# A change to a kernel

A Trainium2 kernel in raw Bass. Each change is traced through the code before it is run; then its result is given, and at the end why.

## The inputs

The reference program's inputs, by name, type and shape:

~~~text
x: float32 [8, 512, 256]
ctx_1024: float32 [8, 1024, 256]
L0_xattn_cos: float32 [1024, 32]
L0_xattn_sin: float32 [1024, 32]
L0_xattn_ln_lat_g: float32 [256]
L0_xattn_ln_lat_b: float32 [256]
L0_xattn_ln_ctx_g: float32 [256]
L0_xattn_ln_ctx_b: float32 [256]
L0_xattn_Wq: float32 [256, 1024]
L0_xattn_Wkv: float32 [256, 2048]
L0_xattn_Wo: float32 [1024, 256]
L0_xattn_bo: float32 [256]
L0_ffn_shared_up: float32 [1, 256, 1024]
L0_ffn_shared_down: float32 [1, 1024, 256]
L0_ffn_routed_up: float32 [8, 256, 1024]
L0_ffn_routed_down: float32 [8, 1024, 256]
L0_ffn_router_w: float32 [256, 8]
~~~

## The kernel

This version passes the check below. Parts that the changes do not touch are left out, as marked.

~~~python
from contextlib import ExitStack
from dataclasses import dataclass
import math
import concourse.bass as bass
from concourse import mybir
F32 = mybir.dt.float32
F32R = mybir.dt.float32r
I32 = mybir.dt.int32
ALU = mybir.AluOpType
ACT = mybir.ActivationFunctionType
AX = mybir.AxisListType
P = 128
# ... lines 13 to 19 left out
        self.S = ctx.shape[1]
# ... lines 21 to 39 left out
def prepare(nc, sh, es, mem, x, ctx_in, cos, sin, lat_g, lat_b, ctx_g, ctx_b, Wq, Wkv, Wo, wpack, keep):
    KD, KT, QT, PAIRS, D, N = sh.KD, sh.KT, sh.QT, sh.PAIRS, sh.D, sh.N
# ... lines 42 to 44 left out
    def sb(name, shape, at=None, dt=F32):
# ... lines 46 to 57 left out
    AT = dict(k_two=0, k_rope=2048, x_raw=4096, probs=7168, k_two_split=13312, o=15360, o6=18432, x_all=25088, v1=30224,
              whole=32272, xn_T=33296, den_sb=34320)
# ... lines 60 to 69 left out
    w_two = sb("w_two", [P, 2, 2, KD, P], AT["whole"], F32R)
    xn = sb("xn0", [P, QT, D], AT["xn_T"])
# ... lines 72 to 77 left out
    tp = [mem.enter_context(nc.psum_tensor(f"tp{i}", [P, 4, P], F32)) for i in range(8)]
# ... lines 79 to 82 left out
    s_hi, s_lo = sem("s_hi"), sem("s_lo")
# ... lines 84 to 104 left out
    def sync(sp):
# ... lines 106 to 110 left out
        with nc.allow_non_contiguous_dma(reason="four vectors of 256 values"):
            for n, ap in enumerate((ctx_g, ctx_b, lat_g, lat_b)):
# ... lines 113 to 117 left out
        to = wpack.rearrange("c p n -> p c n")
        sp.wait_ge(s_lo, KD)
# ... lines 120 to 126 left out
        to = wpack.rearrange("c p n -> p c n")
# ... lines 128 to 147 left out
    def vector(v):
# ... lines 149 to 156 left out
        def apply(dst, src):
            for t in range(QT):
                last = v.tensor_scalar(dst[:, t], src[:, t], xmv[:, t, 0:1], xr[:, t:t + 1], ALU.subtract, ALU.mult)
# ... lines 160 to 174 left out
        for t in BY_DVE:
            v.tensor_scalar(ctx[:, t], ctx[:, t], mv[:, t, 0:1], r[:, t:t + 1], ALU.subtract, ALU.mult).then_inc(s_cnormv, 1)
        for k in range(KD):
            v.wait_ge(s_hi, k + 1)
            v.tensor_tensor(w_all[:, :, :, 1, k], raw[:, 0:2, :, k], w_all[:, :, :, 0, k].bitcast(F32), ALU.subtract).then_inc(s_lo, 1)
# ... lines 180 to 184 left out
        for h in range(2):
# ... lines 186 to 189 left out
            v.tensor_tensor(ctxs[h][:, 1], full[h], ctxs[h][:, 0].bitcast(F32), ALU.subtract).then_inc(s_clo, 1)
# ... lines 191 to 195 left out
    def vector_wv(v):
        for k in range(KD):
            v.wait_ge(s_wvhi, k + 1)
            v.tensor_tensor(wv_part(1, k), wv_whole(k), wv_part(0, k).bitcast(F32), ALU.subtract).then_inc(s_wvlo, 1)
    def vector_rest(v, n, m):
        for i, (whole, high, low) in enumerate(rest_parts()):
            if n <= i < m:
                v.wait_ge(s_hirest, i + 1)
                v.tensor_tensor(low, whole, high.bitcast(F32), ALU.subtract).then_inc(s_lorest, 1)
    def vector_x(v):
        v.wait_ge(s_xrstd, 2)
        for t in range(QT):
            last = v.tensor_scalar(xt[:, t], xn[:, t], xmv[:, t, 0:1], xr[:, t:t + 1], ALU.subtract, ALU.mult)
        last.then_inc(s_xnorm, 1)
    def vector_lats(v):
        v.wait_ge(s_xfull, KD)
        v.tensor_tensor(lats[:, 1], xfull[:], lats[:, 0].bitcast(F32), ALU.subtract).then_inc(s_lats, 1)
    def tensor(pe):
# ... lines 214 to 226 left out
        pe.wait_ge(s_lo, KD)
# ... lines 228 to 237 left out
    def scalar(act):
        for n, ap in enumerate((cos, sin)):
# ... lines 240 to 271 left out
    def scalar_rest(act, n, m):
        for i, (whole, high, low) in enumerate(rest_parts()):
            if n <= i < m:
                act.wait_ge(s_wrest, 32)
                act.activation(high, whole, ACT.Copy).then_inc(s_hirest, 1)
# ... lines 277 to 284 left out
def attention(nc, sh, es, mem, prep, x, ctx_in, bo, router_w, wpack, ctxT, latT, start, xn_d, xnT, xs, den_d, rden_d, keep, e_less):
    KD, KT, QT, PAIRS, D, B, N, S, HD, E = sh.KD, sh.KT, sh.QT, sh.PAIRS, sh.D, sh.B, sh.N, sh.S, sh.HD, sh.E
# ... lines 287 to 296 left out
    LAST = B - 1
# ... lines 298 to 308 left out
    STAGED = [(p, kind, n) for p in range(PAIRS) for _, kind, n in PLAN[p] if kind in "cxt"]
    STAGED_LAST = [(p, kind, n) for p in range(PAIRS) for _, kind, n in PLAN_LAST[p] if kind in "cxt"]
    assert len(STAGED) == 8 and len(STAGED_LAST) == 2
    NORMS = 5
# ... lines 313 to 318 left out
    def last(b):
        return isinstance(b, int) and b == LAST
    def plan(b, p):
        return PLAN_LAST[p] if last(b) else PLAN[p]
    def plan_before(b, p):
        return PLAN[PAIRS - 1] if p == 0 else plan(b, p - 1)
    def before(b, p, count, whole):
        if isinstance(b, int) and b >= LAST:
            return LAST * whole + FIRST + sum(count(u) for u in PLAN_LAST[:p if b == LAST else PAIRS])
        return b * whole + (FIRST + sum(count(u) for u in PLAN[:p]))
# ... lines 329 to 332 left out
    def act_before(b, p, i=0):
        extra = by_act(plan(b, p)[:i]) if p < PAIRS and i else 0
        return before(b, p, by_act, BATCH_ACT) + extra
    def nth(b, p, kind, n=0):
        return [u[1:] for u in plan(b, p)].index((kind, n))
    def has(b, p, kind):
        return any(u[1] == kind for u in plan(b, p))
    def y_before(b, p):
        return b * len(Y_SLOT) + sum(q < p for q in Y_SLOT)
    def stage_no(b, kind, n):
        return [u[1:] for u in (STAGED_LAST if last(b) else STAGED)].index((kind, n))
    def result_norm(b):
        return LAST * NORMS + 1 if last(b) else b * NORMS + NORMS
# ... lines 346 to 359 left out
    x_all = sb("x_all", [P, 2 * QT * D + QT * DW])
# ... lines 361 to 363 left out
    stage_all = sb("stage", [P, 2, 2, N], F32R)
    stage = [stage_all[:, i] for i in range(2)]
    v1 = sb("v_nat1", [P, KT, 2 * P])
    v_nat = [v0, v1]
    whole_all = sb("whole", [P, 2, N])
    whole = [whole_all[:, i] for i in range(2)]
    xn_T = sb("xn_T", [P, KD, N])
    sizes = dict(wv=math.prod(wv.shape[1:]), ctx_all=math.prod(ctx_all.shape[1:]), lats=math.prod(lats.shape[1:]),
                 w_all=math.prod(w_all.shape[1:]), tabs=2 * S, wo=PAIRS * D, k_two=2 * S, k_rope=S, ctx_raw=QT * D, x_raw=QT * D,
                 v0=KT * 2 * P, probs=PROBS * 2 * N, k_split=4 * S, o=PAIRS * N, q_all=5 * N, sums=6 * N, x_all=2 * QT * D + QT * DW,
                 stage=4 * N, v1=KT * 2 * P, whole=2 * N, xn_T=KD * N)
# ... lines 375 to 378 left out
    n_mv = [sb(f"n_mv{i}", [P, QT, 2]) for i in range(NORMS)]
    n_all = [sb(f"n_{what}", [P, NORMS, QT]) for what in ("var", "rstd", "shift")]
    n_var, n_rstd, n_shift = ([t[:, i] for i in range(NORMS)] for t in n_all)
# ... lines 382 to 408 left out
    s_projout = sem("s_projout")
# ... lines 410 to 432 left out
    s_nshift, s_normed = sem("s_nshift"), sem("s_normed")
    s_craw, s_xraw = sem("s_craw"), sem("s_xraw")
    s_lo = sem("s_stagelo")
# ... lines 436 to 442 left out
    s_rstep, s_rmax, s_rexp = sem("s_rstep"), sem("s_rmax"), sem("s_rexp")
    s_tri, s_choice, s_rpass = sem("s_tri"), sem("s_choice"), sem("s_rpass")
    s_rboth, s_rps, s_rrank, s_rscat = sem("s_rboth"), sem("s_rps"), sem("s_rrank"), sem("s_rscat")
# ... lines 446 to 450 left out
        with nc.Fori(0, LAST, engines=[eng.engine], hint_back_edge=True) as b:
# ... lines 452 to 455 left out
    def sync(sp, shared_weights, first_rows):
# ... lines 457 to 471 left out
        for i in range(2):
            sp.sem_inc(s_stage[i], 16)
        sp.sem_inc(s_dena, 16)
        sp.sem_inc(s_denc, 16)
        sp.sem_inc(s_rden, 32)
        def store_norm(to, n, normed):
            if isinstance(to, int):
                sp.wait_ge(s_normed, normed)
# ... lines 480 to 482 left out
        def store_stage(b, kind, n, at):
# ... lines 484 to 490 left out
            sp.wait_ge(s_lo, (LAST if isinstance(b, int) and b == B else b) * len(STAGED) + at + 1)
            sp.dma_start(to, stage[i].bitcast(F32)).then_inc(s_stage[i], 16)
# ... lines 493 to 510 left out
        for i in range(2):
            sp.wait_ge(s_projout, FIRST_USES.index(("k", i, 1)) + 1)
# ... lines 513 to 518 left out
        def slot(b, p):
            def stores(place):
                for at, kind, n in plan(b, p):
                    if kind in "cxt" and at == place:
                        store_stage(b, kind, n, stage_no(b, kind, n))
            if has(b, p, "k"):
                sp.wait_ge(s_projout, act_before(b, p, 1))
                exchange()
            if p == 0:
                sp.wait_ge(*prep["wout"])
                sp.wait_ge(s_yev, y_before(b, 0) + 1)
                sp.dma_start(x_in, x[b].rearrange("(p t) d -> p t d", p=P)).then_inc(s_xin, 16)
            if p == PAIRS - 3 and not last(b):
                for i in range(2):
                    sp.wait_ge(s_stage[i], 16 * (4 * b + 2))
                load_ctx((b + 1) % B, 0)
            spread_den(b * PAIRS + (p + 1))
            if p == PAIRS - 3:
                if not last(b):
                    sp.wait_ge(s_proj, uses_before(b, p) + nth(b, p, "v") + 1)
                    for i in range(2):
                        sp.wait_ge(s_stage[i], 16 * (4 * b + 4))
                    load_ctx((b + 1) % B, 1)
                store_norm(LAST - 1 if last(b) else (b + (B - 1)) % B, b + 1, result_norm(b))
            for place in (1, 2):
                stores(place)
            if p == 2 and not last(b):
                sp.wait_ge(s_proj, uses_before(b, p) + nth(b, p, "c", 1) + 1)
                load_ctx_raw((b + 1) % B, 1)
            if p == PAIRS - 2 and not last(b):
                load_ctx_raw((b + 2) % B, 0)
                load_x_raw((b + 2) % B)
            spread_rden(b * PAIRS + (p + 1))
            if not last(b) or p < HALF:
                sp.wait_ge(s_proj, uses_before(b, p) + nth(b, p, "q") + 1)
                load_w((p + 4) % PAIRS, p % 2)
            if p == PAIRS - 3:
                if not last(b):
                    load_lat((b + 1) % B)
                else:
                    sp.wait_ge(s_proj, uses_before(b, p) + nth(b, p, "q") + 1)
                    shared_weights()
            if last(b) and p == PAIRS - 2:
                sp.wait_ge(s_rope, B * PAIRS)
                first_rows()
        batches(sp, slot)
        def finish():
            store_norm(LAST, B + 1, LAST * NORMS + 2)
            for k in range(KD):
                store_stage(B, "t", k, 2 + k)
        return finish
    def gpsimd(pool):
        prep["gpsimd"](pool)
        def number(dst, pattern, base, per_partition):
            return pool.iota(dst, pattern=pattern, base=base, channel_multiplier=per_partition, allow_small_or_imprecise_dtypes=True)
        spare = xs[sh.SPARE * sh.U:].rearrange("(p t) d -> p t d", p=P)
        pool.wait_ge(prep["const"], 1)
        pool.dma_start(spare, keep["zero"][:].unsqueeze(1).broadcast_to((P, sh.ZERO, DW))).then_inc(s_zero, 16)
        pool.memset(neg_half[:], -0.5)
        pool.memset(tri[:], 1.0).then_inc(s_tri, 1)
        pool.memset(lg, 0.0)
        pool.memset(r_keep[:, :, 0], 0.0)
        pool.memset(r_keep[:, :, 1:], 1.0)
        number(e_less[:], [[1, E]], -E, 0)
        number(region[:], [[sh.REG * sh.U, E]], sh.LEAD * sh.U, 0)
        number(r_next[:, 2:], [[sh.REG * sh.U, E - 2]], (sh.LEAD + 2 * sh.REG) * sh.U, 0)
        number(r_next[:, 0:2], [[sh.REG * sh.U, 2]], sh.LEAD * sh.U - 2 * N, 0)
        pool.wait_ge(s_tri, 1)
        pool.affine_select(out=tri[:], in_=tri[:], compare_op=ALU.is_gt, fill=0.0, base=0, pattern=[[1, P]], channel_multiplier=-1)
        pool.memset(p_sum[1], 1.0)
        pool.memset(u_sb[0], 0.0)
        pool.memset(rden[:], 1.0)
        pool.memset(o[:, HALF:PAIRS - 2], 0.0)
        prep["gpsimd_low"](pool)
        pool.memset(v1[:, STEPS - 2:], 0.0).then_inc(s_zeroed, 1)
        pool.wait_ge(prep["lorest"], 3 * KD)
        pool.memset(probs[:, STEPS - 2 - PROBS:], 0.0).then_inc(s_zeroed, 1)
        pool.wait_ge(*prep["wout"])
        for i in range(2):
            pool.wait_ge(s_w[i], 16)
        pool.memset(x_all[:, QT * D:], 0.0).then_inc(s_zeroed, 1)
        pool.wait_ge(s_zeroed, 3)
        number(xn_rows[:, :, D], [[1, QT]], 1 - 3 * N, QT)
# ... lines 602 to 611 stand in the diff
            ins.then_inc(s_rstep, 1)
            pool.wait_ge(s_rstep, b * META_STEPS + step[0])
            pool.sem_inc(s_rpass, 1)
        def label_rows(b):
            step[0] = 0
            then(b, pool.tensor_scalar(xn_rows[:, :, D], xn_rows[:, :, D], float(N), None, ALU.add))
            pool.wait_ge(s_rboth, b + 1)
            pool.sem_inc(s_rpass, 1)
            then(b, pool.tensor_scalar(xn_rows[:, :, D + 1], r_best[0], float(E), None, ALU.add))
        def finish_labels(b):
            pool.wait_ge(s_rtot, b + 1)
            then(b, pool.tensor_tensor(xn_rows[:, :, D + 2], r_less[:, :, E], r_rtot, ALU.mult))
            pool.tensor_tensor(xn_rows[:, :, D + 3], r_rtot, xn_rows[:, :, D + 2], ALU.subtract).then_inc(s_rmeta, 1)
            assert step[0] == META_STEPS, step[0]
            pool.wait_ge(s_rmeta, b + 1)
            pool.sem_inc(s_rpass, 1)
            pool.wait_ge(s_ridx, b + 1)
            pool.sem_inc(s_rpass, 1)
        def scatter_rows(*tiles):
            for t in tiles:
                for n in range(2):
# ... lines 633 to 641 stand in the diff
            elif p < NORMS:
                rstd(p, b * NORMS + (p + 1))
            if p == 2:
                label_rows(b)
            if p == 3:
                finish_labels(b)
                scatter_rows(0, 1)
            if p == 4:
                scatter_rows(2, 3)
        batches(pool, slot)
        def last_rstd():
            rstd(NORMS - 1, LAST * NORMS + 2)
        def zeroed():
            pool.wait_ge(s_zero, 16)
        return dict(last_rstd=last_rstd, zeroed=zeroed)
    def tensor(pe):
        pe.sem_inc(s_pv, PROBS - 2)
        pe.sem_inc(s_phase, FIRST)
        def products(out, stationary, moving):
            n = 0
            for k in range(KD):
                for a, m in ((0, 0), (0, 1), (1, 0)):
                    last = pe.matmul(out, stationary(a, k), moving(m, k), start=n == 0, stop=n == 3 * KD - 1)
                    n += 1
            return last
        def project(i, to, which, rows):
            products(proj[to][:], lambda a, k: w[i][:, which, a, k],
                     lambda m, k: rows[:, m, k]).then_inc(s_proj, 1)
        def project_v(duo, vbank, to):
            for t in range(2):
                tile = slice((2 * (vbank % 2) + t) * P, (2 * (vbank % 2) + t + 1) * P)
                last = products(proj[to][:, 256 * t:256 * t + 256], lambda a, k: ctxs[vbank // 2][:, a, k, tile],
                                lambda m, k: wv[:, duo, m, k])
            last.then_inc(s_proj, 1)
        def score(i, j):
            for n, (a, m) in enumerate(((0, 0), (0, 1), (1, 0))):
                for head in range(2):
                    own = slice(64 * head, 64 * head + 64)
                    last = pe.matmul(scores[j % 2][:, head], k_split[i][own, a, j * P:(j + 1) * P],
                                     q_split[i][own, m], start=n == 0, stop=n == 2)
            last.then_inc(s_scores, 1)
        def halves(g):
            return slice(64 * g, 64 * g + 64)
        def project_out(y, to):
            pairs, i = ((0, HALF) if y < 2 else (HALF, PAIRS)), y % 2
            for p in range(*pairs):
                for t in range(2):
                    last = pe.matmul(proj[to][:, 256 * t:256 * t + 256], o[:, p, (2 * i + t) * P:(2 * i + t + 1) * P],
                                     wo[:, p], start=p == pairs[0] and t == 0, stop=p == pairs[1] - 1, skip_group_check=True)
            last.then_inc(s_proj, 1)
        def out_by_columns(y):
            pairs, i = ((0, HALF) if y < 2 else (HALF, PAIRS)), y % 2
            for p in range(*pairs):
                for t in range(2):
                    for c in range(2):
                        at = (2 * i + t) * P + 64 * c
                        last = pe.matmul(proj[0][halves(c), 256 * t:256 * t + 256], o[:, p, at:at + 64], wo[:, p],
                                         start=p == pairs[0] and t == 0, stop=p == pairs[1] - 1, skip_group_check=True)
            last.then_inc(s_proj, 1)
        def queries(i, phase):
            n = 0
            for k in range(KD):
                for a, m in ((0, 0), (0, 1), (1, 0)):
                    for g in range(2):
                        to = g ^ phase
                        last = pe.matmul(proj[to][:, 0:256], w[i][halves(g), 1, a, k], lats[halves(g), m, k, 256 * to:256 * to + 256],
                                         start=phase == 0 and n == 0, stop=phase == 1 and n == 3 * KD - 1, skip_group_check=True)
                    n += 1
            last.then_inc((s_phase, s_proj)[phase], 1)
        def keys(i, phase):
            n = 0
            for k in range(KD):
                for a, m in ((0, 0), (0, 1), (1, 0)):
                    for g in range(2):
                        to = g ^ phase
                        last = pe.matmul(proj[to], w[i][halves(g), 0, a, k], ctxs[to][halves(g), m, k],
                                         start=phase == 0 and n == 0, stop=phase == 1 and n == 3 * KD - 1, skip_group_check=True)
                    n += 1
            last.then_inc((s_phase, s_proj)[phase], 1)
        def values(duo, part, phase):
# ... lines 722 to 734 left out
        for at, (kind, i, n) in enumerate(FIRST_USES):
            if at >= 2:
                pe.wait_ge(s_projout, at - 1)
# ... lines 738 to 752 left out
        def transpose_rows(src, k, to, normed):
            pe.wait_ge(s_normed, normed)
# ... lines 755 to 757 left out
        def transpose_halves(src, k, normed, at):
            pe.wait_ge(s_normed, normed)
            pe.sem_inc(s_phase, 1)
# ... lines 761 to 764 left out
        def route(copied, to):
            pe.wait_ge(s_projout, copied)
            for t in range(QT):
                for k in range(KD):
                    last = pe.matmul(to[:, t * E:(t + 1) * E], xn_T[:, k, t * P:(t + 1) * P], rw[:, k],
                                     start=k == 0, stop=k == KD - 1)
            last.then_inc(s_lg, 1)
        def route_by_columns(copied, to):
            pe.wait_ge(s_projout, copied)
            for t in range(QT):
                for k in range(KD):
                    for c in range(2):
                        at = t * P + 64 * c
                        last = pe.matmul(to[halves(c), t * E:(t + 1) * E], xn_T[:, k, at:at + 64], rw[:, k],
                                         start=t == 0 and k == 0, stop=k == KD - 1, skip_group_check=True)
            last.then_inc(s_lg, 1)
        def rank_by_columns(to):
            chosen = r_both[:].rearrange("p t e -> p (t e)")
            for c in range(2):
                for n, m in enumerate((tri[:, halves(c)], ones[:, 0:64])):
# ... lines 785 to 792 left out
        def slot(b, p):
# ... lines 794 to 801 left out
            def banks_free(i):
                pe.wait_ge(s_projout, act_before(b, p, i))
                if i == 0 and any(kind == "y" for _, kind, _ in plan_before(b, p)):
                    pe.wait_ge(s_yev, y_before(b, p) + 1)
            def first_phase_done(kind):
                pe.wait_ge(s_phase, act_before(b, p, nth(b, p, kind) + 1))
            def rows():
                for i, (at, kind, n) in enumerate(plan(b, p)):
                    if kind not in "cxt":
# ... lines 811 to 814 left out
                    if kind == "c":
                        transpose_halves(ctx_raw, n % 2, b * NORMS + (1 if n < 2 else 4), half)
                    elif kind == "x":
                        transpose_halves(x_raw, n, b * NORMS + 3, half)
# ... lines 819 to 826 left out
            def weigh_two(j):
                pe.wait_ge(s_clip, b * (PAIRS * STEPS) + (G + j + 4))
                if j == 0:
                    pe.wait_ge(s_projout, act_before(b, p))
# ... lines 831 to 881 left out
            if p == PAIRS - 1:
                pe.wait_ge(s_dencp, b * PAIRS + (p + 2))
                route_by_columns(act_before(b, p, nth(b, p, "t", 1) + 1), sum_ps[:, before_p % 2])
# ... lines 885 to 908 left out
        def last_out():
            for i in range(2):
                pe.wait_ge(s_projout, act_before(B, 0))
# ... lines 912 to 914 left out
        def last_rows():
            for k in range(KD):
                pe.wait_ge(s_yev, y_before(B, 0) + 1 + k + 1)
                transpose_rows(xn, k, k, LAST * NORMS + 2)
        def last_route():
            route(act_before(B, 0) + KD, proj[0])
        return dict(sums=last_sums, out=last_out, rows=last_rows, route=last_route)
    def scalar(act, split_weights):
        act.sem_inc(s_exp, 2)
        act.sem_inc(s_u, 1)
        act.sem_inc(s_dencp, 1)
        act.sem_inc(s_lgout, 1)
        def exponentiate(j):
            act.activation(probs[:, j % PROBS], scores[j % 2][:], ACT.Exp, scale=float(HD) ** -0.5).then_inc(s_exp, 1)
        def copy_k(half, src, to=kT):
            act.activation(to[:, 512 * half:512 * half + 512], proj[src][:], ACT.Copy).then_inc(s_projout, 1)
        both = proj_all[:].rearrange("p h n -> p (h n)")
        def copy_q(i, src):
            act.activation(q_split[i][:, 0], proj[src][:], ACT.Copy).then_inc(s_qhi, 1)
            act.activation(qT[:], proj[src][:], ACT.Copy).then_inc(s_projout, 1)
        def copy_queries(i):
            src = proj_all[:, :, 0:N // 2]
            act.activation(q_split[i][:, 0].rearrange("p (h n) -> p h n", h=2), src, ACT.Copy).then_inc(s_qhi, 1)
            act.activation(qT[:].rearrange("p (h n) -> p h n", h=2), src, ACT.Copy).then_inc(s_projout, 1)
        def copy_v(i, vbank, src):
            act.activation(v_nat[i][:, 2 * vbank:2 * vbank + 2].rearrange("p t n -> p (t n)"),
                           proj[src][:], ACT.Copy).then_inc(s_projout, 1)
        def copy_keys():
            act.activation(kT, both, ACT.Copy).then_inc(s_projout, 1)
        def copy_values_of(i, part):
            act.activation(v_nat[i][:, 4 * part:4 * part + 4].rearrange("p t n -> p (t n)"), both, ACT.Copy).then_inc(s_projout, 1)
# ... lines 946 to 948 left out
        for at, (kind, i, n) in enumerate(FIRST_USES):
# ... lines 950 to 973 left out
        def to_stage(kind, n, src, at, before):
# ... lines 975 to 978 left out
            if kind == "t":
                act.activation(like(xn_T[:, n]), src, ACT.Copy)
                act.activation(like(stage[i][:, 0]), src, ACT.Copy).then_inc(s_projout, 1)
            else:
                m, k = (0, n % 2) if kind == "c" else (2, n)
                how = dict(bias=gb[:, m + 1, k:k + 1], scale=gb[:, m, k:k + 1])
                act.activation(like(whole[i]), src, ACT.Identity, **how)
                act.activation(like(stage[i][:, 0]), src, ACT.Identity, **how).then_inc(s_projout, 1)
        def normalize(dst, src, i, n):
# ... lines 988 to 990 left out
            last.then_inc(s_normed, 1)
# ... lines 992 to 997 left out
        def slot(b, p):
# ... lines 999 to 1008 left out
            def evict(kinds, only=None):
                for i, (place, kind, n) in enumerate(plan(b, p)):
# ... lines 1011 to 1020 left out
                    elif kind in "cxt":
                        if p == 1:
                            act.wait_ge(*prep["wout"])
                        at = stage_no(b, kind, n)
# ... lines 1025 to 1036 left out
            evict("cxt", 1)
# ... lines 1038 to 1040 left out
            evict("cxt", 2)
# ... lines 1042 to 1067 left out
            if p == NORMS - 1 or p < NORMS and not last(b):
                if p == NORMS - 1:
                    act.wait_ge(s_rscat, SCATTERED * b + SCATTERED)
                    act.wait_ge(s_proj, uses_before(b, 0))
                count = result_norm(b) if p == NORMS - 1 else b * NORMS + (p + 1)
# ... lines 1073 to 1082 left out
        def last_norm():
            act.wait_ge(s_xnout, 16)
            act.wait_ge(s_proj, uses_before(B, 0))
            normalize(xn, x_out, NORMS - 1, LAST * NORMS + 2)
# ... lines 1087 to 1093 left out
    def vector(v, split_weights):
        v.sem_inc(s_add, PROBS)
        v.sem_inc(s_clip, 2)
        v.sem_inc(s_o, 1)
        v.sem_inc(s_yev, 1)
# ... lines 1099 to 1107 left out
        def low_k(i):
            v.tensor_tensor(k_split[i][:, 1], k_rope[:], k_split[i][:, 0].bitcast(F32), ALU.subtract).then_inc(s_klo, 1)
        def low_q(i):
            v.tensor_tensor(q_split[i][:, 1], qT[:], q_split[i][:, 0].bitcast(F32), ALU.subtract).then_inc(s_qlo, 1)
# ... lines 1112 to 1115 left out
        v.wait_ge(s_projout, FIRST_USES.index(("k", 0, 1)) + 1)
# ... lines 1117 to 1126 left out
        v.wait_ge(s_projout, FIRST_USES.index(("q", 0, 0)) + 1)
        low_q(0)
        prep["vector_rest"](v, 3, 3 * KD)
        v.wait_ge(s_projout, FIRST_USES.index(("k", 1, 1)) + 1)
# ... lines 1131 to 1152 left out
        def low_stage(kind, n, at, copied):
            v.wait_ge(s_projout, copied)
            src = xn_T[:, n] if kind == "t" else whole[at % 2]
            v.tensor_tensor(stage[at % 2][:, 1], src, stage[at % 2][:, 0].bitcast(F32), ALU.subtract).then_inc(s_lo, 1)
        def add_norm(m, normed):
            v.wait_ge(s_normed, normed)
# ... lines 1159 to 1172 left out
        def first_choice(b):
# ... lines 1174 to 1177 left out
            then(b, v.tensor_tensor(less, lg, over_e(r_mx), ALU.subtract))
# ... lines 1179 to 1188 left out
            then(b, v.tensor_reduce(r_best[1], r_tmp[:], AX.X, ALU.min))
            then(b, v.tensor_tensor(r_sel[1][:], over_e(r_best[1]), e_bc, ALU.is_equal))
            v.tensor_tensor(r_both[:], r_sel[0][:], r_sel[1][:], ALU.add).then_inc(s_rboth, 1)
        def positions(b):
            v.wait_ge(s_rrank, b + 1)
            then(b, v.tensor_tensor_scan(r_run[:].rearrange("p e t -> p (e t)"), keep, r_count[:].rearrange("p e t -> p (e t)"), 0.0, ALU.mult, ALU.add))
            v.tensor_copy(r_next, r_run[:, :, QT])
            then(b, v.tensor_tensor(r_pos[:], r_rank[:], r_run[:, :, 0:QT].rearrange("p e t -> p t e"), ALU.add))
        def indices(b):
            then(b, v.tensor_tensor(r_sel_all[:], r_sel_all[:], r_pos[:].unsqueeze(1).broadcast_to((P, 2, QT, E)), ALU.mult))
            then(b, v.tensor_reduce(r_posf, r_sel_all[:], AX.X, ALU.add))
            v.tensor_copy(r_idx_all[:], r_posf).then_inc(s_ridx, 1)
            v.wait_ge(s_rexp, b + 1)
            then(b, v.tensor_reduce(r_tot, r_less[:, :, 0:E], AX.X, ALU.add))
            v.reciprocal(r_rtot, r_tot).then_inc(s_rtot, 1)
            assert step[0] == CHOICE_STEPS, step[0]
        def slot(b, p):
            n, G = b * PAIRS, p * STEPS
            def clip(j):
                v.wait_ge(s_exp, b * (PAIRS * STEPS) + (G + j + 4))
                clip_two(j)
            def next_moments():
                if p in (0, 3):
                    v.wait_ge(s_craw, 32 * b + (16 if p == 0 else 32))
                elif p == 1:
                    v.wait_ge(s_xraw, 16 * b + 16)
                elif p == 2:
                    v.wait_ge(s_normed, b * NORMS + 2)
                else:
                    v.wait_ge(s_yev, y_before(b, p) + 1)
                moments((ctx_raw, x_raw, x_raw, ctx_raw, x_out)[p], p, result_norm(b) if p == NORMS - 1 else b * NORMS + (p + 1))
            def add_up(j):
                g = b * (PAIRS * STEPS) + (G + j + 1)
                to = p_sum[p % 2]
                v.wait_ge(s_clip, g + 2)
                if j == 1:
                    v.wait_ge(s_dencp, n + (p + 1))
                    v.tensor_tensor(to, probs[:, 0], probs[:, 1], ALU.add).then_inc(s_add, 2)
                else:
                    v.wait_ge(s_add, g - 1 + PROBS)
                    v.tensor_tensor(to, to, probs[:, j % PROBS], ALU.add).then_inc(s_add, 1)
            def multiply_out():
                q = (p - 2) % PAIRS
                v.wait_ge(s_rden, 32 * PAIRS * b + 32 * (p + 1))
                v.wait_ge(s_u, n + (p + 1))
                if q == 0:
                    v.wait_ge(s_proj, uses_before(b, 0))
                if q == HALF:
                    v.wait_ge(s_proj, uses_before(b, 3))
                v.tensor_tensor(o[:, q], u_sb[p % 2], rden[:], ALU.mult).then_inc(s_o, 1)
            if not (last(b) and p == PAIRS - 1):
                v.wait_ge(s_projout, act_before(b, p))
                low_q((p + 1) % 2)
            if p == 0:
                first_choice(b)
            if p == 2:
                second_choice(b)
            if p == 3:
                positions(b)
            clip(0)
            add_up(1)
            multiply_out()
            if p == NORMS - 1 or p < NORMS and not last(b):
                next_moments()
            if not (last(b) and p == PAIRS - 1):
                v.wait_ge(s_khi, n + (p + 2))
                low_k((p + 1) % 2)
            if p == 3:
                indices(b)
            if p == NORMS:
                add_norm(b + 1, result_norm(b))
            if p == PAIRS - 2:
                v.wait_ge(s_xin, b * 16 + 16)
                v.tensor_tensor(x_in, x_in, bo_bc[:].unsqueeze(1).broadcast_to((P, QT, D)), ALU.add).then_inc(s_bias, 1)
            if last(b) and p == PAIRS - 1:
                split_weights(v, 2)
            clip(2)
            add_up(2)
            add_up(3)
            if has(b, p, "k"):
# ... lines 1269 to 1274 stand in the diff
            add_up(4)
            add_up(5)
            v.wait_ge(s_denb, 16 * PAIRS * b + 16 * (p + 1))
            v.wait_ge(s_denc, 16 * PAIRS * b + 16 * (p + 1))
            v.reciprocal(rden8[:], den8[:]).then_inc(s_recip, 1)
            if not last(b) or p < PAIRS - 2:
                v.wait_ge(s_swap, 64 * PAIRS * b + 64 * (p + 2))
                times_sin()
                v.wait_ge(s_sin, n + (p + 3))
                v.wait_ge(s_cos, n + (p + 3))
                add_rope()
            if last(b) and p == PAIRS - 2:
                split_weights(v, 1)
            if last(b) and p == PAIRS - 1:
                split_weights(v, 3)
                split_weights(v, 4)
            clip(6)
            if p == 1:
                v.wait_ge(s_zeroed, 3)
            if p in Y_SLOT:
                i = nth(b, p, "y", Y_SLOT[p])
                v.wait_ge(s_proj, uses_before(b, p) + i + 1)
                v.wait_ge(s_yev, y_before(b, p) + 1)
                if Y_SLOT[p] == 0:
                    v.wait_ge(s_bias, b + 1)
                    v.wait_ge(s_out, 16 * b + 16)
                out_part(Y_SLOT[p], 0)
            add_up(6)
            add_up(7)
        batches(v, slot)
        def last_sums():
            v.wait_ge(s_rden, 32 * PAIRS * B + 32)
            v.wait_ge(s_u, B * PAIRS + 1)
            v.tensor_tensor(o[:, PAIRS - 2], u_sb[(PAIRS - 2) % 2], rden[:], ALU.mult).then_inc(s_o, 1)
            v.wait_ge(s_last, 1)
            v.reciprocal(rden[:], rden[:]).then_inc(s_last, 1)
            v.wait_ge(s_last, 2)
            v.wait_ge(s_u, B * PAIRS + 2)
            v.tensor_tensor(o[:, PAIRS - 1], u_sb[(PAIRS - 1) % 2], rden[:], ALU.mult).then_inc(s_o, 1)
        def last_out():
            for i in range(2):
                v.wait_ge(s_proj, uses_before(B, 0) + i + 1)
                out_part(2 + i, i)
            v.wait_ge(s_yev, y_before(B, 0) + 3)
            moments(x_out, NORMS - 1, LAST * NORMS + 2)
            norm_shift(NORMS - 1, LAST * NORMS + 2)
            add_norm(B + 1, LAST * NORMS + 2)
        def last_rows():
            for k in range(KD):
                low_stage("t", k, 2 + k, act_before(B, 0) + k + 1)
        return dict(sums=last_sums, out=last_out, rows=last_rows)
    done = dict(
        proj=(s_proj, uses_before(B, 0) + 2 + KD), out=(s_out, 16 * (B + 1)), xn=(s_xnout, 32),
        stage=[(s, 16 * (4 * LAST + 3)) for s in s_stage], klo=(s_klo, B * PAIRS), craw=(s_craw, 16 * (2 * LAST + 1)),
        xraw=(s_xraw, 16 * B), pv=(s_pv, B * PAIRS * STEPS + PROBS), scores=(s_scores, B * PAIRS * STEPS), exp=(s_exp, B * PAIRS * STEPS + 2),
        add=(s_add, B * PAIRS * STEPS + PROBS), u=(s_u, B * PAIRS + 2), last=(s_last, 1), o=(s_o, B * PAIRS + 3),
        v0=(s_pv, (B * PAIRS - 2) * STEPS + PROBS), lo=(s_lo, LAST * len(STAGED) + 4),
        lg=(s_lg, B + 1), lgout=(s_lgout, B + 2), rows_out=(s_out, 16 * B), parts=[(s, 16 * (4 * LAST + 2)) for s in s_stage],
        yev=(s_yev, y_before(B, 0) + 3), projout=(s_projout, act_before(B, 0) + KD), den=(s_den, B * PAIRS + 1))
    loads = [(s_rw, 16), (s_lat, 16 * LAST)] + [(s_ctx[i], 16 * LAST) for i in range(2)] + [(s_w[i], 16 * (3 + 4 * LAST)) for i in range(2)]
    return dict(sync=sync, gpsimd=gpsimd, tensor=tensor, scalar=scalar, vector=vector, sizes=sizes, psum=(scores, sum_ps, proj), done=done,
                loads=loads, next_rows=r_next, scattered=(s_rscat, SCATTERED * B))
@dataclass
class Tile:
    T: object
    c0: object
    u: int
    wu: int
    w: int = 512
    r: object = None
    k: object = None
    no: object = None
    yv: object = None
    batch: object = None
    parts: object = None
    @property
    def half(self):
        return self.w < 512
    @property
    def quarter(self):
# ... lines 1355 to 1367 left out
def experts(nc, sh, es, mem, att, start, xn_d, xnT, xs, shared_up, shared_down, routed_up, routed_down, out, ident, logits, tables, keep):
    KD, QT, D, B, N, E, F = sh.KD, sh.QT, sh.D, sh.B, sh.N, sh.E, sh.F
# ... lines 1370 to 1411 left out
    y_sb = over(AT["stage"], ("y_sb0", [P, QT, D]), ("y_sb1", [P, QT, D]))
    acc0, acc1 = over(AT["v1"], ("acc0", [P, QT, D]), ("acc1", [P, QT, D]))
    acc4, = over(AT["whole"], ("acc4", [P, QT, D]))
    acc5, = over(AT["xn_T"], ("acc5", [P, QT, D]))
# ... lines 1416 to 1429 left out
    stage = [t[:] for t in rows]
# ... lines 1431 to 1514 left out
        last = [small(SMALL // 2 - 1, 0), small(SMALL // 2 - 1, 1), late(), None, None]
# ... lines 1516 to 1542 left out
    def split_shared(which, eng, n):
# ... lines 1544 to 1547 left out
        whole, to = raw[0][m][:, 512 * q:512 * q + 1024], (up, down)[m][0]
        high, low = to[:, 0, 512 * q:512 * q + 1024], to[:, 1, 512 * q:512 * q + 1024]
        if which == "high":
            if c % 4 == 0:
                eng.wait_ge((s_rawup, s_rawdown)[m][0], 16)
            eng.activation(high, whole, ACT.Copy).then_inc(s_whi, 2)
        else:
            eng.wait_ge(s_whi, c + 2)
            eng.tensor_tensor(low, whole, high.bitcast(F32), ALU.subtract).then_inc(s_wlo, 2)
    def sync(sp, finish):
# ... lines 1558 to 1573 left out
        for b in range(HEAD - 2):
            sp.wait_ge(s_up, FT * (b + 1))
            load_part(b + 2, b % 2)
            if b == 0:
                for name in ("scores", "den", "o", "proj", "out", "xn", "lg"):
                    sp.wait_ge(*done[name])
                for i in range(2):
                    sp.dma_start(stage[i][:, :, 0:D], xn_d[i].rearrange("(p t) d -> p t d", p=P)).then_inc(s_stage[i], 16)
# ... lines 1582 to 1646 left out
        for s, n in done["stage"] + att["loads"]:
            sp.wait_ge(s, n)
    def gpsimd(pool, tail):
# ... lines 1650 to 1665 left out
        for s in range(POOL_LOW):
            pool.wait_ge(s_hhi, s + 1)
            pool.tensor_tensor(hid_split[s % 4][:, 1], hid[s % 2][:], hid_split[s % 4][:, 0].bitcast(F32),
                               ALU.subtract).then_inc(s_hlo, 1)
# ... lines 1670 to 1675 left out
        for i in range(2):
            pool.wait_ge(s_stage[i], 16)
            pool.tensor_copy(stage[i][:, :, D:], meta[:, i * QT:(i + 1) * QT]).then_inc(s_meta, 1)
            pool.wait_ge(s_meta, i + 1)
            for t in range(QT):
                for n in range(2):
                    pool.indirect_dma_start(xs, bass.IndirectOffsetOnAxis(ap=idx[n][:, i * QT + t:i * QT + t + 1], axis=0),
                                            stage[i][:, t], None).then_inc(s_scat[i], 16)
                pool.wait_ge(s_scat[i], 16 * 2 * (t + 1))
        pool.wait_ge(*att["scattered"])
        pool.sem_inc(s_scatall, 1)
        pool.sem_inc(s_free, 2)
        pool.wait_ge(s_out, 16 * B)
        landed = 0
        def give_back(t, landed):
# ... lines 1691 to 1699 left out
            pool.sem_inc(s_free, 1)
# ... lines 1701 to 1708 left out
    def tensor(pe, tail):
# ... lines 1710 to 1731 left out
        def down_product(t, f):
# ... lines 1733 to 1743 left out
            for h in range(2 if t.half else 1):
                g = 2 * f + h if t.half else f
                for q in range(t.q):
# ... lines 1747 to 1749 left out
                    for n, (hpart, wp) in enumerate(((0, 0), (1, 0), (0, 1))):
# ... lines 1751 to 1800 left out
    def scalar(act, tail):
# ... lines 1802 to 1815 left out
        def body(t, n, m):
# ... lines 1817 to 1845 left out
            if t.batch is None:
                act.wait_ge(s_dn, t.c0 + t.steps)
                if t.k is not None and not t.half and not isinstance(t.r, int) and t.u == 1:
                    for s_at, n_at in done["stage"]:
# ... lines 1850 to 1856 left out
    def vector(v, tail):
# ... lines 1858 to 1862 left out
        def low_weights(u, wu, c, wide, at):
# ... lines 1864 to 1866 left out
            v.tensor_tensor(dst[:, 1, 512 * q:512 * (q + wide)], raw[u][n][:, 512 * q:512 * (q + wide)],
                            dst[:, 0, 512 * q:512 * (q + wide)].bitcast(F32), ALU.subtract).then_inc(s_wlo, wide)
        def hidden(s, f, wide=N):
            v.wait_ge(s_hhi, s + 1)
            v.tensor_tensor(hid_split[f % 4][:, 1, 0:wide], hid[f % 2][:, 0:wide], hid_split[f % 4][:, 0, 0:wide].bitcast(F32),
                            ALU.subtract).then_inc(s_hlo, 1)
# ... lines 1873 to 1887 left out
        v.tensor_tensor(probs, logits[:], over_e(mx), ALU.subtract).then_inc(s_maxed, 1)
# ... lines 1889 to 1906 left out
        v.tensor_tensor(meta[:, :, 3], gate[0][:], gate[1][:], ALU.subtract)
# ... lines 1908 to 1914 left out
        then(v.tensor_tensor(count[:, 1:E], run[:, 1:E, NT - 1], run[:, 0:E - 1, NT - 1], ALU.subtract))
        v.tensor_copy(base[:, 0:1], next_rows[:, 0:1])
        then(v.tensor_tensor(base[:, 1:E], next_rows[:, 1:E], run[:, 0:E - 1, NT - 1], ALU.subtract))
# ... lines 1918 to 1922 left out
        then(v.tensor_tensor(run, run, counts_et, ALU.subtract))
# ... lines 1924 to 1937 left out
        def first_of(at, end, src):
            scan(end, src)
            then(v.tensor_tensor(at, end, src, ALU.subtract))
# ... lines 1941 to 1954 left out
        def tables(part):
            if part == 0:
                then(v.tensor_tensor(count, count, next_rows, ALU.add))
                v.tensor_copy(pad_at[:], count)
                then(v.tensor_tensor(count, count, region, ALU.subtract))
# ... lines 1960 to 1971 left out
            if part == 2:
# ... lines 1973 to 1976 left out
                then(v.tensor_tensor(single_a, single_a, q_at, ALU.subtract))
# ... lines 1978 to 1982 left out
            if part == 4:
# ... lines 1984 to 1993 left out
                v.sem_inc(s_table, 1)
        def split_rows(n, t):
            if n.half:
                whole = [tp[0][:, 0:KD * n.q].rearrange("p (k q) c -> p k (q c)", k=KD)]
                parts = [(xT[n.u][:, 0, :, 0:n.w], xT[n.u][:, 1, :, 0:n.w])]
            else:
                whole = [bank.rearrange("p a b -> p (a b)") for bank in tp]
                parts = [(xT[n.u][:, 0, k], xT[n.u][:, 1, k]) for k in range(KD)]
            return whole, parts
        def high_rows(n, t):
            v.wait_ge(s_tr, n.r + 1)
            v.wait_ge(s_up, t.c0)
            whole, parts = split_rows(n, t)
            for src, (high, _) in zip(whole, parts):
                last = v.tensor_copy(high, src)
            last.then_inc(s_xhi, 1)
        def low_rows(n, t, i):
            whole, parts = split_rows(n, t)
            v.wait_ge(s_xhi, n.r + 1)
            last = v.tensor_tensor(parts[i][1], whole[i], parts[i][0].bitcast(F32), ALU.subtract)
# ... lines 2014 to 2066 left out
def build(nc, x, ctx_1024, cos, sin, lat_g, lat_b, ctx_g, ctx_b, Wq, Wkv, Wo, bo,
          shared_up, shared_down, routed_up, routed_down, router_w, out):
    sh = Shapes(x, ctx_1024, cos, Wq, routed_up)
    KD, PAIRS, B, N, D = sh.KD, sh.PAIRS, sh.B, sh.N, sh.D
    def dram(name, shape):
        return nc.dram_tensor(name, shape, F32, kind="Internal").ap()
# ... lines 2073 to 2120 left out
def kernel(**inputs):
# ... lines 2122 to 2129 left out
        args.append(nc.dram_tensor(name, a.shape, mybir.dt.from_np(a.dtype), kind="ExternalInput").ap())
    B, N, D = inputs["x"].shape
# ... lines 2132 to 2135 left out
~~~

## The check

Each version is built for the chip and then run in the instruction-level simulator with its race detector on. The run must end, and the outputs must be finite and agree with the reference within bounds. A version can fail by a data race, a semaphore race, a deadlock, NaN or inf, wrong values, a read of memory that it has not written, or a refusal by the build. The simulator fills memory that was never written with NaN and refuses most reads of bytes that still belong to an earlier tile.

## Change 1, to the kernel above

~~~diff
--- before.py
+++ after.py
@@ -602,10 +602,6 @@
         def rstd(i, n):
             pool.wait_ge(s_nvar, n)
             pool.tensor_tensor(n_rstd[i][:], n_var[i][:], neg_half[:], ALU.pow).then_inc(s_nrstd, 1)
-        def low_stage(kind, n, at, copied):
-            pool.wait_ge(s_projout, copied)
-            src = xn_T[:, n] if kind == "t" else whole[at % 2]
-            pool.tensor_tensor(stage[at % 2][:, 1], src, stage[at % 2][:, 0].bitcast(F32), ALU.subtract).then_inc(s_lo, 1)
         step = [0]
         def then(b, ins):
             step[0] += 1
@@ -633,9 +629,6 @@
                     pool.indirect_dma_start(xs, bass.IndirectOffsetOnAxis(ap=r_idx[n][:, t:t + 1], axis=0),
                                             xn_rows[:, t], None).then_inc(s_rscat, 16)
         def slot(b, p):
-            for i, (at, kind, k) in enumerate(plan(b, p)):
-                if kind in "cxt":
-                    low_stage(kind, k, stage_no(b, kind, k), act_before(b, p, i + 1))
             if last(b):
                 if p == NORMS - 1:
                     rstd(NORMS - 1, result_norm(b))
@@ -1269,6 +1262,9 @@
                 v.wait_ge(s_projout, act_before(b, p, 1))
                 v.wait_ge(s_klo, n + (p + 2))
                 times_cos()
+            for i, (at, kind, k) in enumerate(plan(b, p)):
+                if kind in "cxt":
+                    low_stage(kind, k, stage_no(b, kind, k), act_before(b, p, i + 1))
             clip(4)
             if p == NORMS - 1 or p < NORMS and not last(b):
                 norm_shift(p, result_norm(b) if p == NORMS - 1 else b * NORMS + (p + 1))
~~~

### Trace

1. The diff, hunk by hunk.
- Hunk 1 removes the GpSimd `low_stage`: its wait on `s_projout`, its reads of `xn_T`, `whole` and `stage[..][:, 0]`, its write of `stage[..][:, 1]` and its increment of `s_lo`.
- Hunk 2 removes the loop in the pool `slot` that called it for kinds "c", "x", "t".
- Hunk 3 adds the same loop to the vector `slot`, between `times_cos()` and `clip(4)`, calling the vector `low_stage` already defined.

2. Operands. The vector `low_stage` is `v.tensor_tensor(stage[at % 2][:, 1], src, stage[at % 2][:, 0].bitcast(F32), ALU.subtract).then_inc(s_lo, 1)`. All three operands are SBUF tiles over P partitions starting at partition 0, so both inputs start in the same quadrant. Operands and wait match the removed copy.

3. Count of `s_lo`. The vector loop runs in every slot with the same filter, so it gives 8 increments per batch, 2 in the last batch and KD in `last_rows`. With KD = 2 (`2 + k` and four in `done["lo"]`) this is `LAST * len(STAGED) + 4`. All increments now come from one engine, in plan order, so `sp.wait_ge(s_lo, b * 8 + at + 1)` names one instruction.

4. Reuse of `stage` and `whole`. ScalarE's `to_stage` rewrites `whole[i]` and `stage[i][:, 0]`. The store `sp.dma_start(to, stage[i]...)` follows `s_lo` and increments `s_stage[i]`, primed by 16. The waits at the head of `to_stage` (975 to 978) are left out. A wait there on `s_stage` or `s_lo` holds whichever engine raises `s_lo`.

5. Can the new position deadlock? VectorE now stops before `clip(4)` until `s_projout` reaches `act_before(b, p, i + 1)` for every staged unit of the slot, place 1 and place 2. The printed lines show staged units at p = 1 (`if p == 1: act.wait_ge(*prep["wout"])`), p = 2 (`nth(b, p, "c", 1)`, whose transpose waits `s_normed` at `b*5 + 1`) and p = PAIRS-1 ("t", 1). The question is whether those copies need VectorE work after this point.
- ScalarE runs `evict("cxt", 1)` at 1037 and `evict("cxt", 2)` at 1041, four lines apart and ahead of the long stretch 1042 to 1067 and `normalize`. The exponentials around them are left out.
- The transposes wait on `s_normed`: kind "c" on `b*5+1` or `b*5+4`, kind "x" on `b*5+3`, produced by `normalize` at the end of ScalarE slots 0, 3 and 2. `normalize` stands after the evictions in its slot, so a working plan uses norms of earlier slots only, and `norm_shift` after `clip(4)` feeds only the current slot's norm.
- TensorE's `weigh_two(j)` waits `s_clip >= G + j + 4`. With the priming of 2 and two per clip, `clip(j)` brings the count to G + j + 4. `weigh_two(0)` and `weigh_two(2)` are therefore met before the new loop, `weigh_two(4)` only after it. The position of `rows()` on TensorE is left out (831 to 881).
- The printed wait `v.wait_ge(s_projout, act_before(b, p, 1))` just above shows that the slot's first projection is copied out before `clip(4)` in slots with "k".

6. Stage buffers inside one slot. Units alternate `at % 2`. Two units in a slot use different buffers and need only stores from earlier slots. On the sync queue, `stores(1)` and `stores(2)` follow `spread_den` and precede `spread_rden`. VectorE waits `s_denb` and `s_denc` after `add_up(5)`, past the new loop, and `spread_den` is issued before the stores, so no cycle forms there. At p = PAIRS-3, `sp.wait_ge(s_stage[i], 16 * (4 * b + 2))` comes before `spread_den`; it counts one store per buffer of batch b, from earlier slots, whose `s_lo` is raised earlier in VectorE's order. The later wait for `4 * b + 4` precedes that slot's stores, so it too counts earlier slots.

7. Waits removed from GpSimd. Pool loses `s_projout` waits ahead of `rstd`, `label_rows` and `finish_labels`. `rstd` keeps `s_nvar`; its write of `n_rstd[i]` follows VectorE's moments for that norm. At p = 2, `label_rows(b)` writes `xn_rows[:, :, D]` after `rstd(2, ...)`. The previous batch's scatter reads `xn_rows`. ScalarE waits `s_rscat` at `SCATTERED * b + SCATTERED` at p = 4 before that `normalize`, and VectorE's `next_moments` at p = 2 waits `s_normed >= b*5 + 2`, a later `normalize` on the same queue, before raising `s_nvar`. That chain orders the write for b below LAST. In the last batch `rstd(2)` is skipped, but Pool's own code for that branch and PLAN_LAST decide whether a removed wait stood before p = 2; PLAN_LAST is left out, and its two staged units are the "t" pair, late in the batch.

8. Neighbours on VectorE. `times_cos` before and `clip(4)` after touch rope and `probs` buffers, not `stage`, `whole` or `xn_T`.

9. Weighing. Counts, operands and data ordering are unchanged. The riskiest new access is VectorE's read of `stage[at % 2][:, 0]` and `whole`, closed by `v.wait_ge(s_projout, copied)`. The remaining exposure is a cycle through `clip(4)` if a place-2 eviction stands behind later steps, which the printed lines do not show. The forecast is a pass.

Verdict before the run: it passes the check (chance of passing: 66 in 100).

### Result

The version failed with a data race.

~~~text
RaceCondition: Single-core race (core 0)
WRITE(x_all) without proper synchronization with prior op READ(x_all) that updates s_rscat to 800, but this WRITE only waited on s_rscat >= 768. The prior op is SDMA packets on SWDGE queue 0 (qPoolDynamic) engines 0,1,2,3,4,5,6,7,8,9,10,11,12,13,14,15 (#50 on engine 0).
Prior Instruction I-1311 :  PL DMACopy out=[dt.float32@sorted_rows_set:[[260, 44288], [1, 260]]] in=[dt.float32@x_all_set+2048:[[3088, 128], [1, 260]], dt.int32@r_idx_set+4:[[8, 128], [1, 1]], R[Pool_last_index_1309]] queue=qPoolDynamic mode=Copy oob_is_err=True cce_op=AluOpType.bypass single_packet=False ant_dge_precooked=False  update:S[s_rscat]+=16
Current Instruction I-1336 :  PL TensorScalarPtr out=[dt.float32@x_all_set+2304:[[3088, 128], [260, 4]]] in=[dt.float32@x_all_set+2304:[[3088, 128], [260, 4]], 512] op0=AluOpType.add reverse0=False op1=AluOpType.bypass reverse1=False apply_transpose=False is_tensor_scalar_addr=False is_scalar_tensor_tensor=False is_tensor_tensor_scan=False negate_second_output=False  update:S[s_rstep]++1
~~~

## Trying a fix

The write is `label_rows` adding N = 512 to `xn_rows[:, :, D]`; it is covered only to 768. The read is a scatter raising `s_rscat` to 800. Each batch issues eight scatters, 128 counts, so 800 is the second scatter after six batches: batch 6, tile 0, n = 1. Step 7's chain through `rstd(2)` protects batches below LAST, but LAST skips it. What protected LAST was not a wait in PLAN_LAST: likely the "t" units late in batch 6, whose removed Pool `s_projout` waits followed ScalarE's p = 4 wait for `SCATTERED * b + SCATTERED`. Hunk 2 removed them. Pool needs the completion of all earlier batches' scatters before this first label write; waiting there also covers columns D + 1 to D + 3.

~~~diff
--- before.py
+++ after.py
@@ -611,4 +611,5 @@
         def label_rows(b):
             step[0] = 0
+            pool.wait_ge(s_rscat, SCATTERED * b)
             then(b, pool.tensor_scalar(xn_rows[:, :, D], xn_rows[:, :, D], float(N), None, ALU.add))
             pool.wait_ge(s_rboth, b + 1)
~~~

At batch b exactly `SCATTERED * b` counts have been issued by Pool before this wait, and its own batch's scatters come later in its program order, so the wait can neither deadlock nor be raced by them. Batch 0 waits for zero. The later label writes follow on Pool. The remaining risk is another access by Pool, in left-out lines of `experts`, that leaned on the removed `s_projout` waits. A pass is the likelier outcome. Chance of passing: 82 in 100.

The patched version passed the check.

The run confirms that a wait for `SCATTERED * b` at the head of `label_rows` closes the race and that nothing hidden behind it fails; the patched version was not run on a chip. It cures the fault: the count is that of all earlier scatters, and the loop stays on VectorE. Below LAST the wait adds no order; in LAST the label write gives up its overlap with those scatters. PLAN is left out, but `nth(b, p, "t", 1)` under `p == PAIRS - 1` fails unless the second "t" unit stands in that slot, in every batch; where the first one stands is not printed.

## Why change 1 failed

The rule comes from the Trainium skill, "DMA: Bandwidth & Descriptors": the ordering a kernel author has over a DMA is the completion semaphore. Before the change Pool had it indirectly, through the "t" copy's `s_projout` count, which ScalarE raised after its own `s_rscat` wait. A chip is exposed too: scattered rows could carry labels already raised by N (not run).

The trace in hindsight. Step 7 reached the exact write, saw that "In the last batch `rstd(2)` is skipped", and then asked only "whether a removed wait stood before p = 2" inside that batch. It assumed that protection had to come from PLAN_LAST and did not look back across the batch boundary.

The printed code decides the case. `nth(b, p, "t", 1)` at `p == PAIRS - 1` places a removed `s_projout` wait in the last slot of batch LAST-1. The last-batch branch of the pool `slot` is printed and calls `rstd` only at `p == NORMS - 1`. Walking Pool's queue in the failing version from `scatter_rows(2, 3)` of batch LAST-1 to `label_rows(LAST)` finds no wait in the printed lines; part of `batches` is left out, and the message confirms that the write was covered only to 768.

Step 9's "data ordering are unchanged" is false, and it dropped this open question. The cycle through `clip(4)` that it named is no fault of the move: the patched version keeps the loop in that position.

To carry over. When work moves off an engine, its waits leave too: for each later access on that engine that conflicts with an earlier access by a DMA, another engine or, off TensorE, that engine itself (here a write to a buffer that a DMA reads), walk the queue back, across the batch boundary and through the peeled last batch, and find what still orders it behind the earlier access, such as a remaining wait or an explicit drain that implies that the earlier access is complete (here, a wait for the scatter's full completion count).
